# A change to a kernel

A Trainium2 kernel in Tile for eight cores. Each change is traced through the code before it is run; then its result is given, and at the end why.

## The inputs

From the reference program:

~~~python
kernel_name = 'mk_seq_preln_d1_jaxref_r4_b9e82a'
~~~

The reference program's inputs, by name, type and shape, before any split over the cores:

~~~text
L0_attn_qz: bfloat16 [4, 1024, 256]
L0_attn_ternary_factor_u: bfloat16 [1024, 256]
L0_attn_ternary_factor_v: bfloat16 [1024, 256]
L0_ffn_wq: bfloat16 [256, 256]
L0_ffn_wk: bfloat16 [256, 256]
L0_ffn_wv: bfloat16 [256, 256]
L0_ffn_wo: bfloat16 [256, 256]
L0_ffn_w1: bfloat16 [256, 1024]
L0_ffn_w2: bfloat16 [1024, 256]
L0_ffn_w3: bfloat16 [256, 1024]
L0_ffn_attn_norm_w: bfloat16 [256]
L0_ffn_ff_norm_w: bfloat16 [256]
L0_ffn_moe_norm_w: bfloat16 [256]
L0_ffn_router_w: bfloat16 [256, 8]
L0_ffn_ew1: bfloat16 [8, 256, 256]
L0_ffn_ew2: bfloat16 [8, 256, 256]
L0_ffn_ew3: bfloat16 [8, 256, 256]
~~~

## The kernel

This version passes the check below. Parts that the changes do not touch are left out, as marked.

~~~python
import ml_dtypes
import numpy as np
import concourse.bass as bass
from concourse import mybir
from concourse.replica_groups import get_cc_xor_peer_info
BF = mybir.dt.bfloat16
F32 = mybir.dt.float32
ACTF = mybir.ActivationFunctionType
OP = mybir.AluOpType
AX = mybir.AxisListType
EPS = 1e-5
NEG = -30000.0
SAFE = (75.0 / (0.25 * 256.0 * 1.03)) ** 2
def input_shard_spec():
    return {
        "L0_attn_qz": (("core_a", "core_b"), None, None),
        "L0_attn_ternary_factor_u": ("hbm", None),
        "L0_attn_ternary_factor_v": ("hbm", None),
    }
def _tables():
    kc = np.zeros((128, 1024), np.float32)
    qc = np.zeros((2, 128, 512), np.float32)
    for i in range(4):
        kc[32 * i + 16, :] = 1.0
        for j in range(4):
            kc[32 * i + 17 + j, 512 + 128 * j : 512 + 128 * (j + 1)] = 1.0
            qc[0, 32 * i + 17 + j, 128 * j : 128 * (j + 1)] = NEG
    mask = np.where(np.arange(128)[None, :] > np.arange(128)[:, None], NEG, 0.0)
    b16 = ml_dtypes.bfloat16
    return kc, qc.astype(b16), mask.astype(b16)
def kernel(tc, ins, outs):
# ... lines 32 to 43 left out
    with ExitStack() as es:
        sb = es.enter_context(tc.sbuf_pool(name="sb", bufs=1))
        wk = es.enter_context(tc.sbuf_pool(name="wk", bufs=4))
        ps_ctx = tc.psum_pool(name="ps", bufs=1)
        ps = ps_ctx.__enter__()
        def psF():
            return ps.tile([128, 1024], F32, name="F", tag="F", bufs=3)
        def psT():
            return ps.tile([128, 8, 128], BF, name="T", tag="F", bufs=3)
        def psT_f32():
            return ps.tile([128, 512], F32, name="Tf", tag="F", bufs=3)
        def psA():
            return ps.tile([128, 512], F32, name="A", tag="A", bufs=1)
        def psB():
            return ps.tile([128, 512], F32, name="B", tag="B", bufs=1)
        half = nc.sync.partition_id() % 2
        xl = sb.tile([128, 8, 256], BF, name="xl")
        xv = x[0].rearrange("(j two p) d -> two p j d", two=2, p=128)
        uf = sb.tile([128, 4, 256], BF, name="uf")
        vf = sb.tile([128, 4, 256], BF, name="vf")
# ... lines 64 to 68 left out
        recv = sb.tile([128, 8, 256], BF, name="recv")
        gath = sb.tile([128, 7, 4, 256], BF, name="gath")
        ident = sb.tile([128, 128], BF, name="ident")
# ... lines 72 to 74 left out
        mhalf = sb.tile([128, 4], F32, name="mhalf")
        nc.vector.memset(mhalf[:], -0.5)
        def rsqrt(o, i, scale, n):
            nc.gpsimd.tensor_scalar(o, i, scale, EPS, OP.mult, OP.add)
            nc.gpsimd.tensor_tensor(o, o, mhalf[:, 0:n], OP.pow)
        def ln_stats(src, mv):
            st = wk.tile([128, 6], F32, name="bn")
            nc.vector.bn_stats(out=st[:], in_=src)
            nc.vector.bn_aggr(out=mv, in_=st[:])
        fT = {}
        fTt = sb.tile([128, 2, 2, 512], BF, name="fTt", tag="r12")
        for nm, src in (("u", uf), ("v", vf)):
# ... lines 87 to 93 left out
        z = sb.tile([128, 8, 256], BF, name="z", tag="r4")
        mv1 = sb.tile([128, 8, 2], F32, name="mv1")
        rs1 = sb.tile([128, 8], F32, name="rs1")
        nm1 = sb.tile([128, 8], F32, name="nm1")
        zT = sb.tile([128, 2, 1024], BF, name="zT", tag="r5")
# ... lines 99 to 118 left out
        def late(ins_):
            tc.add_manual_dep(ins_.ins, xd.ins.name,
                              mybir.DependencyInfo(mybir.DependencyClass.Sync, mybir.DependencyReason.DATA),
                              reason="weights after the tokens")
        def wload(name, k, n, t=None):
            if t is None:
                t = sb.tile([128, k, n], BF, name="w_" + name)
            late(nc.sync.dma_start(out=t[:, :, :], in_=ins["L0_ffn_" + name].rearrange("(k p) n -> p k n", p=128)))
            return t
        wqk = sb.tile([128, 2, 2, 256], BF, name="wqk", tag="r14")
# ... lines 129 to 132 left out
        kc = sb.tile([128, 512], BF, name="kc")
        late(nc.sync.dma_start(out=kc[:], in_=kc_d[:]))
        kb = sb.tile([128, 1], F32, name="kb")
        late(nc.sync.dma_start(out=kb[:], in_=kb_d[:]))
        qc = sb.tile([128, 512], BF, name="qc")
        late(nc.sync.dma_start(out=qc[:], in_=qc_d[bass.ds(half, 1)].rearrange("o p q -> (o p) q")))
        cmask = sb.tile([128, 128], BF, name="cmask")
        late(nc.sync.dma_start(out=cmask[:], in_=mk_d[:]))
        bones = sb.tile([128, 128], F32, name="bones")
        late(nc.sync.dma_start(out=bones[:], in_=bo_d[:]))
        identf = sb.tile([128, 128], F32, name="identf")
        late(nc.sync.dma_start(out=identf[:], in_=id_d[:]))
        ew = {}
        for nm in ("ew1", "ew3", "ew2"):
            t = sb.tile([128, 8, 2, 256], BF, name=nm)
            late(nc.sync.dma_start(out=t[:], in_=ins["L0_ffn_" + nm].rearrange("e (k p) n -> p e k n", p=128)))
            ew[nm] = t
        wop = sb.tile([128, 4, 256], BF, name="wop")
# ... lines 151 to 155 left out
        for nm in ("attn_norm_w", "ff_norm_w", "moe_norm_w"):
            t = sb.tile([128, 256], BF, name=nm)
            late(nc.sync.dma_start(out=t[:], in_=ins["L0_ffn_" + nm][:].partition_broadcast(128)))
            nw[nm] = t
        wqp = sb.tile([128, 2, 16, 32], BF, name="wqp")
        wkp = sb.tile([128, 2, 16, 32], BF, name="wkp")
# ... lines 162 to 166 left out
        def evict(o, i):
            cnt[0] += 1
            if cnt[0] % 2:
                nc.vector.tensor_copy(o, i)
            else:
                nc.scalar.copy(out=o, in_=i)
        UT = sb.tile([128, 4, 1024], BF, name="UT", tag="r1")
        VT = sb.tile([128, 4, 1024], BF, name="VT", tag="r2")
        Ut = sb.tile([128, 4, 8, 128], BF, name="Ut", tag="r3")
        Vt = sb.tile([128, 4, 8, 128], BF, name="Vt", tag="r9")
        def proj(dst, nm, hp, eng):
            F = psF()
            for n in range(2):
                for k in range(2):
                    nc.tensor.matmul(F[:, n * 512 : (n + 1) * 512], lhsT=fT[nm][:, k, hp * 128 : (hp + 1) * 128],
                                     rhs=zT[:, k, n * 512 : (n + 1) * 512], start=(k == 0), stop=(k == 1))
            if eng == "a":
                nc.scalar.copy(out=dst[:, hp, :], in_=F[:])
            else:
                nc.vector.tensor_copy(dst[:, hp, :], F[:])
        def projN(dst, nm, hp):
            F = psF()
            for t in range(8):
                for k in range(2):
                    nc.tensor.matmul(F[:, t * 128 : (t + 1) * 128], lhsT=zT[:, k, t * 128 : (t + 1) * 128],
                                     rhs=fT[nm][:, k, hp * 128 : (hp + 1) * 128], start=(k == 0), stop=(k == 1))
            nc.vector.tensor_copy(dst[:, hp, :, :].rearrange("p t r -> p (t r)"), F[:])
        v1T = sb.tile([128, 4, 1024], BF, name="v1T", tag="r7")
        v2T = sb.tile([128, 4, 1024], BF, name="v2T", tag="r8")
        part1 = sb.tile([128, 1024], F32, name="part1", tag="r6")
        pairs = []
        for hp in range(4):
            for ti, th in enumerate((1, 0)):
                order = (0, 2, 4, 6) if ti == 0 else (4, 6, 0, 2)
                for pos, st in enumerate(order):
                    pairs.append((hp, th, st, ti, pos))
        live, sgT, acc = {}, {}, {}
        def do_F(p, j):
            hp, th, st, ti, pos = pairs[p]
            F = psF()
# ... lines 207 to 211 left out
            if j == 0:
                live[p] = wk.tile([128, 2, 2, 512], BF, name="sg", tag="sg", bufs=4)
            sg = live[p]
            nc.scalar.activation(sg[:, j, :, :].rearrange("p a t -> p (a t)"), F[:], ACTF.Sigmoid, scale=1.0 / 1024.0)
            if j == 1:
                t = wk.tile([128, 2, 2, 4, 128], BF, name="sgT", tag="sgT", bufs=3)
# ... lines 218 to 220 left out
        def do_v2(p):
            hp, th, st, ti, pos = pairs[p]
            if pos == 0:
                acc["v2"] = psA()
            A = acc["v2"]
            for j in range(2):
                for a in range(2):
                    nc.tensor.matmul(A[a * 64 : (a + 1) * 64, :], lhsT=Ut[:, hp, st + j, a * 64 : a * 64 + 64],
                                     rhs=live[p][:, j, a, :], start=(pos == 0 and j == 0), stop=(pos == 3 and j == 1))
            if pos == 3:
                nc.vector.tensor_copy(v2T[:, hp, th * 512 : (th + 1) * 512], A[:])
        def do_v1(p):
# ... lines 233 to 235 left out
            B = acc["v1"]
# ... lines 237 to 248 left out
        Gs = sb.tile([128, 8, 256], BF, name="Gs", tag="r10")
        xg = sb.tile([128, 8, 256], F32, name="xg", tag="r11")
        xr = xg
        x2 = sb.tile([128, 8, 256], F32, name="x2", tag="r1")
        def do_G(t0):
            G = ps.tile([128, 2, 256], F32, name="G", tag="F", bufs=3)
            for i in range(2):
                n = 0
                for src, fac in ((v1T, uf), (v2T, vf)):
                    for hp in range(4):
                        nc.tensor.matmul(G[:, i, :], lhsT=src[:, hp, (t0 + i) * 128 : (t0 + i + 1) * 128],
                                         rhs=fac[:, hp, :], start=(n == 0), stop=(n == 7))
                        n += 1
            sl = slice(t0, t0 + 2)
            nc.scalar.activation(Gs[:, sl, :], G[:], ACTF.Copy, scale=1.0 / 1024.0)
            dst, addend = (x2, xr) if t0 < 4 else (xg, xl)
            nc.vector.scalar_tensor_tensor(out=dst[:, sl, :], in0=G[:], scalar=1.0 / 1024.0, in1=addend[:, sl, :],
                                           op0=OP.mult, op1=OP.add)
        def send(src_q):
            for arm in tc.SwitchCoreId([mybir.EngineType.Pool]):
                pr = get_cc_xor_peer_info(arm.logical, 1, node_id_4=arm.node_id_4)
                cc.remote_dma(recv[:, 4 * (1 - src_q) : 4 * (1 - src_q) + 4, :], Gs[:, 4 * src_q : 4 * src_q + 4, :],
                              remote_sem=cc.sems[src_q], pid=pr.peer_pid, routing_id=pr.peer_routing_id,
                              dma_engine_mask=pr.peer_dma_mask)
        flag = sb.tile([128, 1], mybir.dt.int32, name="flag")
        gsum = sb.tile([128, 4], F32, name="gsum")
        def bound():
            for g in range(4):
                gq = psT_f32()
                for w, wt in enumerate((wqp, wkp)):
                    for k in range(2):
                        wg = wt[:, k, 4 * g : 4 * g + 4, :].rearrange("p h d -> p (h d)")
                        nc.tensor.matmul(gq[:, w * 128 : (w + 1) * 128], lhsT=wg, rhs=wg, start=(k == 0), stop=(k == 1))
                gm = wk.tile([128, 128], F32, name="gm", tag="gm", bufs=1)
                nc.vector.tensor_tensor(gm[:], gq[:, 0:128], bones[:], OP.mult)
                nc.vector.tensor_tensor(gm[:], gm[:], gq[:, 128:256], OP.mult)
                nc.vector.tensor_reduce(gsum[:, g : g + 1], gm[:], AX.X, OP.add)
            gq = psT_f32()
            nc.tensor.matmul(gq[:, 0:4], lhsT=bones[:], rhs=gsum[:], start=True, stop=True)
            gmx = sb.tile([128, 1], F32, name="gmx")
            nc.vector.tensor_reduce(gmx[:], gq[:, 0:4], AX.X, OP.max)
            gq = psT_f32()
            nc.tensor.matmul(gq[0:1, 0:128], lhsT=gmx[:], rhs=identf[:], start=True, stop=True)
            nc.vector.tensor_reduce(gmx[0:1, :], gq[0:1, 0:128], AX.X, OP.max)
            nc.vector.tensor_scalar(gmx[0:1, :], gmx[0:1, :], SAFE, None, OP.is_le)
            nc.vector.tensor_scalar(flag[0:1, :], gmx[0:1, :], -1.0, 1.0, OP.mult, OP.add)
        LAG = 3
        NP = len(pairs)
        extra = {}
        for hp in range(1, 4):
            b0 = 8 * (hp - 1)
            extra[b0 + 2] = lambda hp=hp: proj(UT, "u", hp, "v")
            extra[b0 + 3] = lambda hp=hp: proj(VT, "v", hp, "v")
            extra[b0 + 5] = lambda hp=hp: projN(Ut, "u", hp)
            extra[b0 + 6] = lambda hp=hp: projN(Vt, "v", hp)
        extra[NP - 6] = bound
        with tc.manual_schedule(engines={mybir.EngineType.PE, mybir.EngineType.SP}):
            proj(UT, "u", 0, "v")
            proj(VT, "v", 0, "a")
            for p in range(NP + LAG):
                if p < NP:
                    do_F(p, 0)
                    do_F(p, 1)
                if p == 0:
                    projN(Ut, "u", 0)
                if p == 1:
                    projN(Vt, "v", 0)
                if p in extra:
                    extra[p]()
                if p == NP - 1:
                    warm = sb.tile([128, 1], BF, name="warm")
# ... lines 320 to 322 left out
                if p >= LAG:
                    do_v1(p - LAG)
                if p == NP:
                    do_G(4)
                if p == NP + 1:
                    do_G(6)
        w1 = wload("w1", 2, 1024)
        w3 = wload("w3", 2, 1024)
        w2 = wload("w2", 8, 256)
        cc = es.enter_context(
            tc.collective(replica_groups=[list(range(8))], shared_outs=[recv[:], gath[:]], sems=4)
        )
        send(1)
        cc.wait_inc(cc.sems[1], 16, acquire=[recv[:, 0:4, :]])
        for i in range(2):
            nc.gpsimd.tensor_tensor(xr[:, 2 * i : 2 * i + 2, :], xl[:, 2 * i : 2 * i + 2, :],
                                    recv[:, 2 * i : 2 * i + 2, :], OP.add)
        with tc.manual_schedule(engines={mybir.EngineType.PE}):
            do_G(0)
            do_G(2)
        send(0)
        cc.wait_inc(cc.sems[0], 16, acquire=[recv[:, 4:8, :]])
        ps_ctx.__exit__(None, None, None)
        ps = es.enter_context(tc.psum_pool(name="ps2", bufs=1, reuse_waits="tile"))
        def psS():
            return ps.tile([128, 512], F32, name="S", tag="S", bufs=6)
        def psT():
            return ps.tile([128, 8, 128], BF, name="T", tag="S", bufs=6)
        def psA():
            return ps.tile([128, 512], F32, name="A", tag="A", bufs=1)
        def psB():
            return ps.tile([128, 512], F32, name="B", tag="B", bufs=1)
        z2 = sb.tile([128, 8, 256], BF, name="z2", tag="r4")
        z2f = sb.tile([128, 4, 256], F32, name="z2f", tag="r6")
        z2l = sb.tile([128, 4, 256], BF, name="z2l", tag="r13")
        mv2 = sb.tile([128, 8, 2], F32, name="mv2")
        rs2 = sb.tile([128, 8], F32, name="rs2")
        z2T = sb.tile([128, 2, 1024], BF, name="z2T", tag="r5")
        z2lT = sb.tile([128, 2, 512], BF, name="z2lT", tag="r14")
        KT = sb.tile([128, 4, 1024], BF, name="KT", tag="r2")
        QT = sb.tile([128, 4, 512], BF, name="QT", tag="r12")
        vp = sb.tile([128, 8, 16, 32], BF, name="vp", tag="r9")
        nc.gpsimd.memset(vp[:], 1.0)
        nm2 = sb.tile([128, 4], F32, name="nm2")
        zs = [0]
        def ln2(t0):
            sl = slice(t0, t0 + 2)
            if t0 >= 4:
                nc.vector.tensor_tensor(x2[:, sl, :], xg[:, sl, :], recv[:, sl, :], OP.add)
            for t in (t0, t0 + 1):
                ln_stats(x2[:, t, :], mv2[:, t, :])
            rsqrt(rs2[:, sl], mv2[:, sl, 1], 1.0, 2)
            if t0 < 4:
                nc.vector.scalar_tensor_tensor(out=nm2[:, sl], in0=mv2[:, sl, 0], scalar=-1.0, in1=rs2[:, sl],
                                               op0=OP.mult, op1=OP.mult)
            tp = psT()
            for i in range(2):
                t = t0 + i
                nc.vector.tensor_scalar(z2[:, t, :], x2[:, t, :], mv2[:, t, 0:1], rs2[:, t : t + 1],
                                        OP.subtract, OP.mult)
                for k in range(2):
                    nc.tensor.transpose(tp[:, 2 * k + i, :], z2[:, t, k * 128 : (k + 1) * 128], ident[:])
            nc.vector.tensor_copy(z2T[:, :, t0 * 128 : (t0 + 2) * 128],
                                  tp[:, 0:4, :].rearrange("p (k i) s -> p k (i s)", k=2))
            if t0 < 4:
                for t in (t0, t0 + 1):
                    nc.scalar.activation(z2f[:, t, :], x2[:, t, :], ACTF.Identity, bias=nm2[:, t : t + 1],
                                         scale=rs2[:, t : t + 1])
                nc.vector.tensor_tensor(z2l[:, sl, :], z2f[:, sl, :], z2[:, sl, :], OP.subtract)
        def qproj():
            for g in range(4):
                F = psS()
                for k in range(2):
                    nc.tensor.matmul(F[:], lhsT=wqp[:, k, 4 * g : 4 * g + 4, :].rearrange("p h d -> p (h d)"),
                                     rhs=z2T[:, k, 0:512], start=(k == 0), stop=(k == 1))
                nc.vector.tensor_tensor(QT[:, g, :], F[:], qc[:], OP.add)
        def kproj(hh):
            for g in range(4):
                F = psS()
                for k in range(2):
                    nc.tensor.matmul(F[:], lhsT=wkp[:, k, 4 * g : 4 * g + 4, :].rearrange("p h d -> p (h d)"),
                                     rhs=z2T[:, k, hh * 512 : (hh + 1) * 512], start=(k == 0), stop=(k == 1))
                if hh == 0:
                    nc.scalar.activation(KT[:, g, 0:512], F[:], ACTF.Identity, bias=kb[:])
                else:
                    nc.vector.tensor_tensor(KT[:, g, 512:1024], F[:], kc[:], OP.add)
        def vproj(t0):
            F = psS()
            for i in range(2):
                for k in range(2):
                    nc.tensor.matmul(F[:, i * 256 : (i + 1) * 256], lhsT=z2T[:, k, (t0 + i) * 128 : (t0 + i + 1) * 128],
                                     rhs=wv[:, k, :], start=(k == 0), stop=(k == 1))
            nc.scalar.copy(out=vp[:, t0 : t0 + 2, :, 0:16], in_=F[:].rearrange("p (i h d) -> p i h d", i=2, d=16))
        def lowT():
            tp = psT()
            for k in range(2):
                for i in range(4):
                    nc.tensor.transpose(tp[:, 4 * k + i, :], z2l[:, i, k * 128 : (k + 1) * 128], ident[:])
            nc.vector.tensor_copy(z2lT[:], tp[:].rearrange("p (k i) s -> p k (i s)", k=2))
        gbc = sb.tile([128, 8, 512], BF, name="gbc", tag="r8")
        gateb = sb.tile([128, 4, 8], BF, name="gateb")
        def router():
            lg = psS()
            for i in range(4):
                n = 0
                for src in (z2T, z2lT):
                    for k in range(2):
                        nc.tensor.matmul(lg[:, i * 8 : (i + 1) * 8], lhsT=src[:, k, i * 128 : (i + 1) * 128], rhs=rw[:, k, :],
                                         start=(n == 0), stop=(n == 3))
                        n += 1
            lgv = lg[:, 0:32].rearrange("p (i e) -> p i e", e=8)
            lmax = sb.tile([128, 4], F32, name="lmax")
            nc.vector.tensor_reduce(lmax[:], lgv, AX.X, OP.max)
            ev = sb.tile([128, 4, 8], F32, name="ev")
            nc.vector.tensor_tensor(ev[:], lgv, lmax[:].unsqueeze(2).to_broadcast([128, 4, 8]), OP.subtract)
            nc.scalar.activation(ev[:], ev[:], ACTF.Exp)
            esum = sb.tile([128, 4], F32, name="esum")
            nc.vector.tensor_reduce(esum[:], ev[:], AX.X, OP.add)
            nc.vector.reciprocal(esum[:], esum[:])
            top = sb.tile([128, 4, 8], F32, name="top")
            rep = sb.tile([128, 4, 8], F32, name="rep")
            for i in range(4):
                nc.vector.max(out=top[:, i, :], in_=ev[:, i, :])
            nc.vector.memset(top[:, :, 2:8], -5.0)
            for i in range(4):
                nc.vector.match_replace(out=rep[:, i, :], in_to_replace=top[:, i, :], in_values=ev[:, i, :], imm_value=0.0)
            gate = sb.tile([128, 4, 8], F32, name="gate")
            nc.vector.tensor_tensor(gate[:], ev[:], rep[:], OP.subtract)
            nc.vector.tensor_tensor(gateb[:], gate[:], esum[:].unsqueeze(2).to_broadcast([128, 4, 8]), OP.mult)
        def gates():
            for e in range(8):
                gp = psS()
                for i in range(4):
                    nc.tensor.matmul(gp[:, i * 128 : (i + 1) * 128], lhsT=gateb[:, i, e : e + 1].to_broadcast([128, 128]),
                                     rhs=ident[:], start=True, stop=True)
                nc.scalar.activation(gbc[:, e, :], gp[:], ACTF.Copy, scale=0.5)
        def row_maxima():
            mx = wk.tile([128, 4, 2, 16], F32, name="mx", tag="mx", bufs=1)
            mpad = wk.tile([128, 16, 32], BF, name="mpad", tag="mpad", bufs=1)
            nc.vector.memset(mpad[:], 0.0)
            for j in range(4):
                n = (j + 1) * 128
                for h in range(16):
                    g, i = h // 4, h % 4
                    for w in range(2):
                        F = psS()
                        nc.tensor.matmul(F[:, 0:n], lhsT=QT[32 * i : 32 * i + 32, g, j * 128 : (j + 1) * 128],
                                         rhs=KT[32 * i : 32 * i + 32, g, w * 512 : w * 512 + n],
                                         start=True, stop=(w == 1), tile_position=(32 * i, 0))
                        if w == 0:
                            nc.tensor.matmul(F[:, j * 128 : n], lhsT=ident[:], rhs=cmask[:], start=False, stop=True,
                                             skip_group_check=True)
                        nc.vector.tensor_reduce(mx[:, j, w, h : h + 1], F[:, 0:n], AX.X, OP.max)
                nc.vector.tensor_tensor(mx[:, j, 0, :], mx[:, j, 0, :], mx[:, j, 1, :], OP.max)
                nc.vector.tensor_scalar(mpad[:, :, 16], mx[:, j, 0, :], -1.0, None, OP.mult)
                tp = psT()
                for g in range(4):
                    nc.tensor.transpose(tp[:, g, :], mpad[:, 4 * g : 4 * g + 4, :].rearrange("p h d -> p (h d)"), ident[:])
                nc.vector.tensor_tensor(QT[:, :, j * 128 : (j + 1) * 128], QT[:, :, j * 128 : (j + 1) * 128],
                                        tp[:, 0:4, :], OP.add)
        oT = sb.tile([128, 4, 512], BF, name="oT", tag="r10")
        shuf = [16 + i if i < 16 else i for i in range(32)]
        pvs, Ps = {}, {}
        def att_S(st):
            hf, g, j = st
            q0 = 256 * hf
            lo = max(128 * j, q0)
            n = q0 + 256 - lo
            F = [psS() for _ in range(4)]
            for w in range(2):
                kt = 4 * w + j
                for i in range(4):
                    nc.tensor.matmul(F[i][:, w * 256 : w * 256 + n],
                                     lhsT=KT[32 * i : 32 * i + 32, g, kt * 128 : (kt + 1) * 128],
                                     rhs=QT[32 * i : 32 * i + 32, g, lo : lo + n],
                                     start=True, stop=True, tile_position=(32 * i, 0))
            P = wk.tile([128, 4, 2, 256], BF, name="P", tag="sg", bufs=4)
            for i in range(4):
                nc.scalar.activation(P[:, i, :, 0:n], F[i][:].rearrange("p (w n) -> p w n", w=2)[:, :, 0:n],
                                     ACTF.Exp, scale=0.25)
            if lo == 128 * j:
                nc.gpsimd.affine_select(out=P[:, :, 0, 0:128], in_=P[:, :, 0, 0:128],
                                        pattern=[[0, 4], [1, 128]], compare_op=OP.is_ge, fill=0.0,
                                        base=0, channel_multiplier=-1)
            Ps[st] = P
        def att_PV(st):
            hf, g, j = st
            q0 = 256 * hf
            lo = max(128 * j, q0)
            n = q0 + 256 - lo
            if j == 0:
                pvs[0] = psA()
            pv, P = pvs[0], Ps.pop(st)
            for w in (1, 0):
                kt = 4 * w + j
                for i in range(4):
                    nc.tensor.matmul(pv[32 * i : 32 * i + 32, lo - q0 : 256], lhsT=vp[:, kt, 4 * g + i, :],
                                     rhs=P[:, i, w, 0:n], start=(j == 0 and w == 1), stop=True,
                                     tile_position=(0, 32 * i), skip_group_check=True)
            if j == 2 * hf + 1:
                sm = wk.tile([128, 256], F32, name="sm", tag="sm", bufs=2)
                nc.vector.stream_shuffle(sm[:], pv[:, 0:256], shuf)
                rc = wk.tile([128, 256], F32, name="rc", tag="rc", bufs=2)
                nc.vector.reciprocal(rc[:], sm[:])
                nc.vector.tensor_tensor(oT[:, g, q0 : q0 + 256], pv[:, 0:256], rc[:], OP.mult)
        def rms_scale(src):
            junk = wk.tile([128, 256], BF, name="junk", tag="junk", bufs=2)
            ss = wk.tile([128, 1], F32, name="ss", tag="ss", bufs=4)
            nc.scalar.activation(junk[:], src, ACTF.Square, accum_out=ss[:])
            rs = wk.tile([128, 1], F32, name="rs", tag="rs", bufs=4)
            rsqrt(rs[:], ss[:], 1.0 / 256.0, 1)
            return rs
        def glu(wa, wb, rhs, dst):
            H = [psS(), psS()]
            for w, wt in enumerate((wa, wb)):
                for m in range(2):
                    for k in range(2):
                        nc.tensor.matmul(H[w][:, m * 256 : (m + 1) * 256], lhsT=wt(k, m), rhs=rhs(k),
                                         start=(k == 0), stop=(k == 1))
            th_ = wk.tile([128, 2, 256], BF, name="th_", tag="th_", bufs=2)
            nc.scalar.activation(th_[:].rearrange("p m n -> p (m n)"), H[0][:], ACTF.Tanh, scale=0.5)
            am = wk.tile([128, 2, 256], BF, name="am", tag="am", bufs=2)
            hv = [h[:].rearrange("p (m n) -> p m n", m=2) for h in H]
            nc.vector.scalar_tensor_tensor(out=am[:], in0=th_[:], scalar=1.0, in1=hv[0], op0=OP.add, op1=OP.mult)
            nc.vector.tensor_tensor(dst, am[:], hv[1], OP.mult)
        base = sb.tile([128, 4, 256], F32, name="base", tag="r11")
        hfl = sb.tile([128, 4, 256], F32, name="hfl", tag="r7")
        hb = sb.tile([128, 4, 256], BF, name="hb", tag="r13")
        hT = sb.tile([128, 2, 512], BF, name="hT", tag="r14")
        fg = sb.tile([128, 8, 512], BF, name="fg", tag="r3")
        ob = sb.tile([128, 4, 256], BF, name="ob")
        g2s, mos = {}, {}
        def exp_H(hf, e):
            q0 = 256 * hf
            gg = wk.tile([128, 2, 256], BF, name="gg", tag="gg", bufs=2)
            glu(lambda k, m: ew["ew1"][:, e, k, m * 128 : (m + 1) * 128],
                lambda k, m: ew["ew3"][:, e, k, m * 128 : (m + 1) * 128],
                lambda k: z2T[:, k, q0 : q0 + 256], gg[:])
            g2 = wk.tile([128, 2, 256], BF, name="g2", tag="g2", bufs=3)
            nc.gpsimd.tensor_tensor(g2[:], gg[:], gbc[:, e : e + 1, q0 : q0 + 256].to_broadcast([128, 2, 256]), OP.mult)
            g2s[hf, e] = g2
        def exp_O(hf, e):
            if e == 0:
                mos[0] = psB()
            mo, g2 = mos[0], g2s.pop((hf, e))
            for m in range(2):
                for i in range(2):
                    nc.tensor.matmul(mo[:, i * 256 : (i + 1) * 256], lhsT=g2[:, m, i * 128 : (i + 1) * 128],
                                     rhs=ew["ew2"][:, e, m, :], start=(e == 0 and m == 0 and i == 0),
                                     stop=(e == 7 and m == 1), skip_group_check=True)
            if e == 7:
                ms = wk.tile([128, 2, 256], F32, name="ms", tag="ms", bufs=1)
                nc.vector.tensor_copy(ms[:].rearrange("p i n -> p (i n)"), mo[:])
                for i in range(2):
                    t = 2 * hf + i
                    rs = rms_scale(ms[:, i, :])
                    nc.vector.scalar_tensor_tensor(out=base[:, t, :], in0=ms[:, i, :], scalar=rs[:],
                                                   in1=nw["moe_norm_w"][:], op0=OP.mult, op1=OP.mult)
                    nc.gpsimd.tensor_tensor(base[:, t, :], base[:, t, :], x2[:, t, :], OP.add)
        def dense_a(hf):
            q0 = 256 * hf
            ao = psS()
            for i in range(2):
                t = 2 * hf + i
                for g in range(4):
                    nc.tensor.matmul(ao[:, i * 256 : (i + 1) * 256], lhsT=oT[:, g, t * 128 : (t + 1) * 128],
                                     rhs=wop[:, g, :], start=(g == 0), stop=(g == 3))
                rs = rms_scale(ao[:, i * 256 : (i + 1) * 256])
                tm = wk.tile([128, 256], F32, name="tm", tag="tm", bufs=2)
                nc.vector.scalar_tensor_tensor(out=tm[:], in0=ao[:, i * 256 : (i + 1) * 256], scalar=rs[:],
                                               in1=nw["attn_norm_w"][:], op0=OP.mult, op1=OP.mult)
                nc.vector.tensor_tensor(hb[:, t, :], tm[:], z2f[:, t, :], OP.add)
                nc.gpsimd.tensor_tensor(hfl[:, t, :], tm[:], z2f[:, t, :], OP.add)
                nc.gpsimd.tensor_tensor(base[:, t, :], base[:, t, :], hfl[:, t, :], OP.add)
        def dense_t(hf):
            q0 = 256 * hf
            tp = psT()
            for i in range(2):
                for k in range(2):
                    nc.tensor.transpose(tp[:, 2 * k + i, :], hb[:, 2 * hf + i, k * 128 : (k + 1) * 128], ident[:])
            nc.vector.tensor_copy(hT[:, :, q0 : q0 + 256], tp[:, 0:4, :].rearrange("p (k i) s -> p k (i s)", k=2))
        def dense_h(hf, u):
            q0 = 256 * hf
            glu(lambda k, m: w1[:, k, (2 * u + m) * 128 : (2 * u + m + 1) * 128],
                lambda k, m: w3[:, k, (2 * u + m) * 128 : (2 * u + m + 1) * 128],
                lambda k: hT[:, k, q0 : q0 + 256], fg[:, 2 * u : 2 * u + 2, q0 : q0 + 256])
        def dense_o(hf, i):
            if i == 0:
                mos[1] = psB()
            fo = mos[1]
            t = 2 * hf + i
            for m in range(8):
                nc.tensor.matmul(fo[:, i * 256 : (i + 1) * 256], lhsT=fg[:, m, t * 128 : (t + 1) * 128],
                                 rhs=w2[:, m, :], start=(m == 0), stop=(m == 7))
            rs = wk.tile([128, 1], F32, name="rs", tag="rs", bufs=4)
            junk = wk.tile([128, 256], BF, name="junk", tag="junk", bufs=2)
            ss = wk.tile([128, 1], F32, name="ss", tag="ss", bufs=4)
            nc.scalar.activation(junk[:], fo[:, i * 256 : (i + 1) * 256], ACTF.Square, scale=0.5, accum_out=ss[:])
            rsqrt(rs[:], ss[:], 1.0 / 256.0, 1)
            tm = wk.tile([128, 256], F32, name="tm", tag="tm", bufs=2)
            nc.vector.scalar_tensor_tensor(out=tm[:], in0=fo[:, i * 256 : (i + 1) * 256], scalar=rs[:],
                                           in1=ffh[:], op0=OP.mult, op1=OP.mult)
            nc.vector.tensor_tensor(ob[:, t, :], tm[:], base[:, t, :], OP.add)
        ffh = sb.tile([128, 256], F32, name="ffh")
        nc.gpsimd.tensor_scalar(ffh[:], nw["ff_norm_w"][:], 0.5, None, OP.mult)
        ov = out.rearrange("b (j two p) d -> b two p j d", two=2, p=128)
        def gather(hf):
            sl = slice(2 * hf, 2 * hf + 2)
            total = 0
            for arm in tc.SwitchCoreId([mybir.EngineType.Pool]):
                r = arm.logical % 8
                if r:
                    pr = get_cc_xor_peer_info(arm.logical, r, node_id_4=arm.node_id_4)
                    cc.remote_dma(gath[:, r - 1, sl, :], ob[:, sl, :], remote_sem=cc.sems[2 + hf], pid=pr.peer_pid,
                                  routing_id=pr.peer_routing_id, dma_engine_mask=pr.peer_dma_mask)
                else:
                    n = sum(get_cc_xor_peer_info(arm.logical, q, node_id_4=arm.node_id_4).peer_dma_mask.bit_count()
                            for q in range(1, 8))
                    cc.wait_inc(cc.sems[2 + hf], n, acquire=[gath[:, :, sl, :]])
        ex = [(hf, e) for hf in (1, 0) for e in range(8)]
        done = [0]
        def expert_unit():
            n = done[0]
            done[0] += 1
            if n < 16:
                exp_H(*ex[n])
            if 1 <= n <= 16:
                exp_O(*ex[n - 1])
        pe = {mybir.EngineType.PE}
        with tc.manual_schedule(engines=pe):
            ln2(0)
            ln2(2)
            lowT()
            qproj()
            kproj(0)
# ... lines 658 to 660 left out
            gates()
            for _ in range(3):
                expert_unit()
            ln2(4)
            expert_unit()
            ln2(6)
            expert_unit()
            kproj(1)
            vproj(4)
            vproj(6)
        unsafe = nc.values_load(flag[0:1, 0:1], engines=[mybir.EngineType.PE, mybir.EngineType.DVE],
                                min_val=0, max_val=1)
        with tc.If(unsafe):
            row_maxima()
        steps1 = [(1, g, j) for g in range(4) for j in range(4)]
        steps0 = [(0, g, j) for g in range(4) for j in range(2)]
        with tc.manual_schedule(engines=pe):
            for n, st in enumerate(steps1):
                att_S(st)
                if n % 4 != 3:
                    expert_unit()
# ... lines 682 to 695 left out
            att_S(steps0[7])
            dense_o(1, 0)
            att_PV(steps0[6])
            dense_o(1, 1)
            att_PV(steps0[7])
        gather(1)
        with tc.manual_schedule(engines=pe):
# ... lines 703 to 706 left out
            for i in range(2):
                dense_o(0, i)
        gather(0)
        is0 = nc.sync.partition_id() == 0
        with tc.If(is0):
            for hf in (1, 0):
                sl = slice(2 * hf, 2 * hf + 2)
                nc.sync.dma_start(out=ov[0, 0][:, sl, :], in_=ob[:, sl, :])
                for r in range(1, 8):
                    nc.sync.dma_start(out=ov[r // 2, r % 2][:, sl, :], in_=gath[:, r - 1, sl, :])
~~~

## The check

Each version is built for the chip and then run in the instruction-level simulator with its race detector on. The run must end, and the outputs must be finite and agree with the reference within bounds. A version can fail by a data race, a semaphore race, a deadlock, NaN or inf, wrong values, a read of memory that it has not written, or a refusal by the build. The simulator fills memory that was never written with NaN and refuses most reads of bytes that still belong to an earlier tile. Tile gives a tile its slot at its first write; tiles of one tag take their slots in the order in which the code first writes them, while other ready work may be reordered; a deadlock over slots is found when the kernel is built.

## Change 1, to the kernel above

~~~diff
--- before.py
+++ after.py
@@ -191,6 +191,8 @@
                     nc.tensor.matmul(F[:, t * 128 : (t + 1) * 128], lhsT=zT[:, k, t * 128 : (t + 1) * 128],
                                      rhs=fT[nm][:, k, hp * 128 : (hp + 1) * 128], start=(k == 0), stop=(k == 1))
             nc.vector.tensor_copy(dst[:, hp, :, :].rearrange("p t r -> p (t r)"), F[:])
+        def natT(dst, src, hp):
+            nc.sync.dma_start_transpose(out=dst[:, hp, :, :], in_=src[:, hp, :])
         v1T = sb.tile([128, 4, 1024], BF, name="v1T", tag="r7")
         v2T = sb.tile([128, 4, 1024], BF, name="v2T", tag="r8")
         part1 = sb.tile([128, 1024], F32, name="part1", tag="r6")
@@ -272,26 +274,30 @@
                               dma_engine_mask=pr.peer_dma_mask)
         flag = sb.tile([128, 1], mybir.dt.int32, name="flag")
         gsum = sb.tile([128, 4], F32, name="gsum")
-        def bound():
-            for g in range(4):
+        gmx = sb.tile([128, 1], F32, name="gmx")
+        def bound(st):
+            if st < 2:
+                for g in (2 * st, 2 * st + 1):
+                    gq = psT_f32()
+                    for w, wt in enumerate((wqp, wkp)):
+                        for k in range(2):
+                            wg = wt[:, k, 4 * g : 4 * g + 4, :].rearrange("p h d -> p (h d)")
+                            nc.tensor.matmul(gq[:, w * 128 : (w + 1) * 128], lhsT=wg, rhs=wg, start=(k == 0),
+                                             stop=(k == 1))
+                    gm = wk.tile([128, 128], F32, name="gm", tag="gm", bufs=2)
+                    nc.vector.tensor_tensor(gm[:], gq[:, 0:128], bones[:], OP.mult)
+                    nc.vector.tensor_tensor(gm[:], gm[:], gq[:, 128:256], OP.mult)
+                    nc.vector.tensor_reduce(gsum[:, g : g + 1], gm[:], AX.X, OP.add)
+            elif st == 2:
                 gq = psT_f32()
-                for w, wt in enumerate((wqp, wkp)):
-                    for k in range(2):
-                        wg = wt[:, k, 4 * g : 4 * g + 4, :].rearrange("p h d -> p (h d)")
-                        nc.tensor.matmul(gq[:, w * 128 : (w + 1) * 128], lhsT=wg, rhs=wg, start=(k == 0), stop=(k == 1))
-                gm = wk.tile([128, 128], F32, name="gm", tag="gm", bufs=1)
-                nc.vector.tensor_tensor(gm[:], gq[:, 0:128], bones[:], OP.mult)
-                nc.vector.tensor_tensor(gm[:], gm[:], gq[:, 128:256], OP.mult)
-                nc.vector.tensor_reduce(gsum[:, g : g + 1], gm[:], AX.X, OP.add)
-            gq = psT_f32()
-            nc.tensor.matmul(gq[:, 0:4], lhsT=bones[:], rhs=gsum[:], start=True, stop=True)
-            gmx = sb.tile([128, 1], F32, name="gmx")
-            nc.vector.tensor_reduce(gmx[:], gq[:, 0:4], AX.X, OP.max)
-            gq = psT_f32()
-            nc.tensor.matmul(gq[0:1, 0:128], lhsT=gmx[:], rhs=identf[:], start=True, stop=True)
-            nc.vector.tensor_reduce(gmx[0:1, :], gq[0:1, 0:128], AX.X, OP.max)
-            nc.vector.tensor_scalar(gmx[0:1, :], gmx[0:1, :], SAFE, None, OP.is_le)
-            nc.vector.tensor_scalar(flag[0:1, :], gmx[0:1, :], -1.0, 1.0, OP.mult, OP.add)
+                nc.tensor.matmul(gq[:, 0:4], lhsT=bones[:], rhs=gsum[:], start=True, stop=True)
+                nc.vector.tensor_reduce(gmx[:], gq[:, 0:4], AX.X, OP.max)
+            else:
+                gq = psT_f32()
+                nc.tensor.matmul(gq[0:1, 0:128], lhsT=gmx[:], rhs=identf[:], start=True, stop=True)
+                nc.vector.tensor_reduce(gmx[0:1, :], gq[0:1, 0:128], AX.X, OP.max)
+                nc.vector.tensor_scalar(gmx[0:1, :], gmx[0:1, :], SAFE, None, OP.is_le)
+                nc.vector.tensor_scalar(flag[0:1, :], gmx[0:1, :], -1.0, 1.0, OP.mult, OP.add)
         LAG = 3
         NP = len(pairs)
         extra = {}
@@ -299,9 +305,13 @@
             b0 = 8 * (hp - 1)
             extra[b0 + 2] = lambda hp=hp: proj(UT, "u", hp, "v")
             extra[b0 + 3] = lambda hp=hp: proj(VT, "v", hp, "v")
-            extra[b0 + 5] = lambda hp=hp: projN(Ut, "u", hp)
-            extra[b0 + 6] = lambda hp=hp: projN(Vt, "v", hp)
-        extra[NP - 6] = bound
+            if hp == 2:
+                extra[b0 + 5] = lambda hp=hp: natT(Ut, UT, hp)
+            else:
+                extra[b0 + 5] = lambda hp=hp: projN(Ut, "u", hp)
+            extra[b0 + 6] = lambda hp=hp: natT(Vt, VT, hp)
+        for st, p in enumerate((25, 26, 27, 28)):
+            extra[p] = lambda st=st: bound(st)
         with tc.manual_schedule(engines={mybir.EngineType.PE, mybir.EngineType.SP}):
             proj(UT, "u", 0, "v")
             proj(VT, "v", 0, "a")
@@ -330,12 +340,14 @@
         w3 = wload("w3", 2, 1024)
         w2 = wload("w2", 8, 256)
         cc = es.enter_context(
-            tc.collective(replica_groups=[list(range(8))], shared_outs=[recv[:], gath[:]], sems=4)
+            tc.collective(replica_groups=[list(range(8))], shared_outs=[recv[:], gath[:]], sems=5)
         )
+        unsafe = nc.values_load(flag[0:1, 0:1], engines=[mybir.EngineType.PE, mybir.EngineType.DVE],
+                                min_val=0, max_val=1)
         send(1)
         cc.wait_inc(cc.sems[1], 16, acquire=[recv[:, 0:4, :]])
         for i in range(2):
-            nc.gpsimd.tensor_tensor(xr[:, 2 * i : 2 * i + 2, :], xl[:, 2 * i : 2 * i + 2, :],
+            nc.vector.tensor_tensor(xr[:, 2 * i : 2 * i + 2, :], xl[:, 2 * i : 2 * i + 2, :],
                                     recv[:, 2 * i : 2 * i + 2, :], OP.add)
         with tc.manual_schedule(engines={mybir.EngineType.PE}):
             do_G(0)
@@ -365,16 +377,13 @@
         nc.gpsimd.memset(vp[:], 1.0)
         nm2 = sb.tile([128, 4], F32, name="nm2")
         zs = [0]
-        def ln2(t0):
+        def ln2_stats(t0):
             sl = slice(t0, t0 + 2)
-            if t0 >= 4:
-                nc.vector.tensor_tensor(x2[:, sl, :], xg[:, sl, :], recv[:, sl, :], OP.add)
             for t in (t0, t0 + 1):
                 ln_stats(x2[:, t, :], mv2[:, t, :])
             rsqrt(rs2[:, sl], mv2[:, sl, 1], 1.0, 2)
-            if t0 < 4:
-                nc.vector.scalar_tensor_tensor(out=nm2[:, sl], in0=mv2[:, sl, 0], scalar=-1.0, in1=rs2[:, sl],
-                                               op0=OP.mult, op1=OP.mult)
+        def ln2_z(t0):
+            sl = slice(t0, t0 + 2)
             tp = psT()
             for i in range(2):
                 t = t0 + i
@@ -382,13 +391,22 @@
                                         OP.subtract, OP.mult)
                 for k in range(2):
                     nc.tensor.transpose(tp[:, 2 * k + i, :], z2[:, t, k * 128 : (k + 1) * 128], ident[:])
+            if t0 < 4:
+                nc.vector.scalar_tensor_tensor(out=nm2[:, sl], in0=mv2[:, sl, 0], scalar=-1.0, in1=rs2[:, sl],
+                                               op0=OP.mult, op1=OP.mult)
             nc.vector.tensor_copy(z2T[:, :, t0 * 128 : (t0 + 2) * 128],
                                   tp[:, 0:4, :].rearrange("p (k i) s -> p k (i s)", k=2))
-            if t0 < 4:
-                for t in (t0, t0 + 1):
-                    nc.scalar.activation(z2f[:, t, :], x2[:, t, :], ACTF.Identity, bias=nm2[:, t : t + 1],
-                                         scale=rs2[:, t : t + 1])
-                nc.vector.tensor_tensor(z2l[:, sl, :], z2f[:, sl, :], z2[:, sl, :], OP.subtract)
+        def ln2_low(t0):
+            sl = slice(t0, t0 + 2)
+            for t in (t0, t0 + 1):
+                nc.scalar.activation(z2f[:, t, :], x2[:, t, :], ACTF.Identity, bias=nm2[:, t : t + 1],
+                                     scale=rs2[:, t : t + 1])
+            nc.vector.tensor_tensor(z2l[:, sl, :], z2f[:, sl, :], z2[:, sl, :], OP.subtract)
+        def ln2_peer(t0):
+            sl = slice(t0, t0 + 2)
+            nc.vector.tensor_tensor(x2[:, sl, :], xg[:, sl, :], recv[:, sl, :], OP.add)
+            ln2_stats(t0)
+            ln2_z(t0)
         def qproj():
             for g in range(4):
                 F = psS()
@@ -449,8 +467,8 @@
             gate = sb.tile([128, 4, 8], F32, name="gate")
             nc.vector.tensor_tensor(gate[:], ev[:], rep[:], OP.subtract)
             nc.vector.tensor_tensor(gateb[:], gate[:], esum[:].unsqueeze(2).to_broadcast([128, 4, 8]), OP.mult)
-        def gates():
-            for e in range(8):
+        def gates(es_):
+            for e in es_:
                 gp = psS()
                 for i in range(4):
                     nc.tensor.matmul(gp[:, i * 128 : (i + 1) * 128], lhsT=gateb[:, i, e : e + 1].to_broadcast([128, 128]),
@@ -481,7 +499,6 @@
                 nc.vector.tensor_tensor(QT[:, :, j * 128 : (j + 1) * 128], QT[:, :, j * 128 : (j + 1) * 128],
                                         tp[:, 0:4, :], OP.add)
         oT = sb.tile([128, 4, 512], BF, name="oT", tag="r10")
-        shuf = [16 + i if i < 16 else i for i in range(32)]
         pvs, Ps = {}, {}
         def att_S(st):
             hf, g, j = st
@@ -520,11 +537,13 @@
                                      rhs=P[:, i, w, 0:n], start=(j == 0 and w == 1), stop=True,
                                      tile_position=(0, 32 * i), skip_group_check=True)
             if j == 2 * hf + 1:
-                sm = wk.tile([128, 256], F32, name="sm", tag="sm", bufs=2)
-                nc.vector.stream_shuffle(sm[:], pv[:, 0:256], shuf)
-                rc = wk.tile([128, 256], F32, name="rc", tag="rc", bufs=2)
-                nc.vector.reciprocal(rc[:], sm[:])
-                nc.vector.tensor_tensor(oT[:, g, q0 : q0 + 256], pv[:, 0:256], rc[:], OP.mult)
+                pT = wk.tile([128, 8, 32], F32, name="pT", tag="pT", bufs=2)
+                nc.vector.transpose(pT[:].rearrange("p c r -> p (c r)"), pv[:, 0:256])
+                rc = wk.tile([128, 8], F32, name="rc", tag="rc", bufs=2)
+                nc.vector.reciprocal(rc[:], pT[:, :, 16])
+                oN = wk.tile([128, 8, 32], BF, name="oN", tag="oN", bufs=2)
+                nc.vector.tensor_tensor(oN[:], pT[:], rc[:].unsqueeze(2).to_broadcast([128, 8, 32]), OP.mult)
+                nc.vector.transpose(oT[:, g, q0 : q0 + 256], oN[:].rearrange("p c r -> p (c r)"))
         def rms_scale(src):
             junk = wk.tile([128, 256], BF, name="junk", tag="junk", bufs=2)
             ss = wk.tile([128, 1], F32, name="ss", tag="ss", bufs=4)
@@ -551,13 +570,17 @@
         hT = sb.tile([128, 2, 512], BF, name="hT", tag="r14")
         fg = sb.tile([128, 8, 512], BF, name="fg", tag="r3")
         ob = sb.tile([128, 4, 256], BF, name="ob")
-        g2s, mos = {}, {}
+        ggs, g2s, mos = {}, {}, {}
         def exp_H(hf, e):
             q0 = 256 * hf
-            gg = wk.tile([128, 2, 256], BF, name="gg", tag="gg", bufs=2)
+            gg = wk.tile([128, 2, 256], BF, name="gg", tag="gg", bufs=3)
             glu(lambda k, m: ew["ew1"][:, e, k, m * 128 : (m + 1) * 128],
                 lambda k, m: ew["ew3"][:, e, k, m * 128 : (m + 1) * 128],
                 lambda k: z2T[:, k, q0 : q0 + 256], gg[:])
+            ggs[hf, e] = gg
+        def exp_G(hf, e):
+            q0 = 256 * hf
+            gg = ggs.pop((hf, e))
             g2 = wk.tile([128, 2, 256], BF, name="g2", tag="g2", bufs=3)
             nc.gpsimd.tensor_tensor(g2[:], gg[:], gbc[:, e : e + 1, q0 : q0 + 256].to_broadcast([128, 2, 256]), OP.mult)
             g2s[hf, e] = g2
@@ -581,15 +604,15 @@
                     nc.gpsimd.tensor_tensor(base[:, t, :], base[:, t, :], x2[:, t, :], OP.add)
         def dense_a(hf):
             q0 = 256 * hf
-            ao = psS()
             for i in range(2):
                 t = 2 * hf + i
+                ao = psS()
                 for g in range(4):
-                    nc.tensor.matmul(ao[:, i * 256 : (i + 1) * 256], lhsT=oT[:, g, t * 128 : (t + 1) * 128],
+                    nc.tensor.matmul(ao[:, 0:256], lhsT=oT[:, g, t * 128 : (t + 1) * 128],
                                      rhs=wop[:, g, :], start=(g == 0), stop=(g == 3))
-                rs = rms_scale(ao[:, i * 256 : (i + 1) * 256])
+                rs = rms_scale(ao[:, 0:256])
                 tm = wk.tile([128, 256], F32, name="tm", tag="tm", bufs=2)
-                nc.vector.scalar_tensor_tensor(out=tm[:], in0=ao[:, i * 256 : (i + 1) * 256], scalar=rs[:],
+                nc.vector.scalar_tensor_tensor(out=tm[:], in0=ao[:, 0:256], scalar=rs[:],
                                                in1=nw["attn_norm_w"][:], op0=OP.mult, op1=OP.mult)
                 nc.vector.tensor_tensor(hb[:, t, :], tm[:], z2f[:, t, :], OP.add)
                 nc.gpsimd.tensor_tensor(hfl[:, t, :], tm[:], z2f[:, t, :], OP.add)
@@ -607,69 +630,78 @@
                 lambda k, m: w3[:, k, (2 * u + m) * 128 : (2 * u + m + 1) * 128],
                 lambda k: hT[:, k, q0 : q0 + 256], fg[:, 2 * u : 2 * u + 2, q0 : q0 + 256])
         def dense_o(hf, i):
-            if i == 0:
-                mos[1] = psB()
-            fo = mos[1]
+            fo = psS()
             t = 2 * hf + i
             for m in range(8):
-                nc.tensor.matmul(fo[:, i * 256 : (i + 1) * 256], lhsT=fg[:, m, t * 128 : (t + 1) * 128],
+                nc.tensor.matmul(fo[:, 0:256], lhsT=fg[:, m, t * 128 : (t + 1) * 128],
                                  rhs=w2[:, m, :], start=(m == 0), stop=(m == 7))
             rs = wk.tile([128, 1], F32, name="rs", tag="rs", bufs=4)
             junk = wk.tile([128, 256], BF, name="junk", tag="junk", bufs=2)
             ss = wk.tile([128, 1], F32, name="ss", tag="ss", bufs=4)
-            nc.scalar.activation(junk[:], fo[:, i * 256 : (i + 1) * 256], ACTF.Square, scale=0.5, accum_out=ss[:])
+            nc.scalar.activation(junk[:], fo[:, 0:256], ACTF.Square, scale=0.5, accum_out=ss[:])
             rsqrt(rs[:], ss[:], 1.0 / 256.0, 1)
             tm = wk.tile([128, 256], F32, name="tm", tag="tm", bufs=2)
-            nc.vector.scalar_tensor_tensor(out=tm[:], in0=fo[:, i * 256 : (i + 1) * 256], scalar=rs[:],
+            nc.vector.scalar_tensor_tensor(out=tm[:], in0=fo[:, 0:256], scalar=rs[:],
                                            in1=ffh[:], op0=OP.mult, op1=OP.mult)
             nc.vector.tensor_tensor(ob[:, t, :], tm[:], base[:, t, :], OP.add)
         ffh = sb.tile([128, 256], F32, name="ffh")
         nc.gpsimd.tensor_scalar(ffh[:], nw["ff_norm_w"][:], 0.5, None, OP.mult)
         ov = out.rearrange("b (j two p) d -> b two p j d", two=2, p=128)
-        def gather(hf):
-            sl = slice(2 * hf, 2 * hf + 2)
-            total = 0
+        def gather(hf, a, b, q):
+            sl = slice(2 * hf + a, 2 * hf + b)
+            sem = cc.sems[2 + q]
             for arm in tc.SwitchCoreId([mybir.EngineType.Pool]):
                 r = arm.logical % 8
                 if r:
                     pr = get_cc_xor_peer_info(arm.logical, r, node_id_4=arm.node_id_4)
-                    cc.remote_dma(gath[:, r - 1, sl, :], ob[:, sl, :], remote_sem=cc.sems[2 + hf], pid=pr.peer_pid,
+                    cc.remote_dma(gath[:, r - 1, sl, :], ob[:, sl, :], remote_sem=sem, pid=pr.peer_pid,
                                   routing_id=pr.peer_routing_id, dma_engine_mask=pr.peer_dma_mask)
                 else:
                     n = sum(get_cc_xor_peer_info(arm.logical, q, node_id_4=arm.node_id_4).peer_dma_mask.bit_count()
                             for q in range(1, 8))
-                    cc.wait_inc(cc.sems[2 + hf], n, acquire=[gath[:, :, sl, :]])
+                    cc.wait_inc(sem, n, acquire=[gath[:, :, sl, :]])
         ex = [(hf, e) for hf in (1, 0) for e in range(8)]
         done = [0]
         def expert_unit():
             n = done[0]
             done[0] += 1
+            if 2 <= n <= 17:
+                exp_O(*ex[n - 2])
             if n < 16:
                 exp_H(*ex[n])
-            if 1 <= n <= 16:
-                exp_O(*ex[n - 1])
+                exp_G(*ex[n])
         pe = {mybir.EngineType.PE}
+        with tc.manual_schedule(engines={mybir.EngineType.PE, mybir.EngineType.DVE}):
+            ln2_stats(0)
+            ln2_stats(2)
+            ln2_z(0)
+            ln2_z(2)
+            ln2_low(0)
+            qproj()
+            ln2_low(2)
         with tc.manual_schedule(engines=pe):
-            ln2(0)
-            ln2(2)
+            kproj(0)
+            exp_H(1, 0)
             lowT()
-            qproj()
-            kproj(0)
             router()
             vproj(0)
             vproj(2)
-            gates()
-            for _ in range(3):
-                expert_unit()
-            ln2(4)
+            exp_H(1, 1)
+            done[0] = 2
+            gates(range(0, 4))
+            exp_G(1, 0)
+            exp_G(1, 1)
             expert_unit()
-            ln2(6)
+            gates(range(4, 8))
+            expert_unit()
+            ln2_peer(4)
+            expert_unit()
+            ln2_peer(6)
             expert_unit()
             kproj(1)
             vproj(4)
             vproj(6)
-        unsafe = nc.values_load(flag[0:1, 0:1], engines=[mybir.EngineType.PE, mybir.EngineType.DVE],
-                                min_val=0, max_val=1)
+            expert_unit()
         with tc.If(unsafe):
             row_maxima()
         steps1 = [(1, g, j) for g in range(4) for j in range(4)]
@@ -677,8 +709,9 @@
         with tc.manual_schedule(engines=pe):
             for n, st in enumerate(steps1):
                 att_S(st)
-                if n % 4 != 3:
-                    expert_unit()
+                if n % 4 != 3 or n == 3:
+                    if done[0] < 18:
+                        expert_unit()
                 if n:
                     att_PV(steps1[n - 1])
             att_S(steps0[0])
@@ -698,19 +731,20 @@
             att_PV(steps0[6])
             dense_o(1, 1)
             att_PV(steps0[7])
-        gather(1)
+        gather(1, 0, 2, 0)
         with tc.manual_schedule(engines=pe):
             dense_a(0)
             dense_t(0)
             for u in range(4):
                 dense_h(0, u)
-            for i in range(2):
-                dense_o(0, i)
-        gather(0)
+            dense_o(0, 0)
+        gather(0, 0, 1, 1)
+        with tc.manual_schedule(engines=pe):
+            dense_o(0, 1)
+        gather(0, 1, 2, 2)
         is0 = nc.sync.partition_id() == 0
         with tc.If(is0):
-            for hf in (1, 0):
-                sl = slice(2 * hf, 2 * hf + 2)
+            for sl in (slice(2, 4), slice(0, 1), slice(1, 2)):
                 nc.sync.dma_start(out=ov[0, 0][:, sl, :], in_=ob[:, sl, :])
                 for r in range(1, 8):
                     nc.sync.dma_start(out=ov[r // 2, r % 2][:, sl, :], in_=gath[:, r - 1, sl, :])
~~~

### Trace

1. The diff in order.
- `natT`: new SP transposing DMA, `src[:, hp, :]` to `dst[:, hp, :, :]`.
- `bound` split into four stages; `gmx` hoisted; `gm` gets 2 buffers.
- `extra`: `natT` for Ut at hp 2 and for Vt at hp 1, 2, 3; bound at p = 25 to 28.
- Collective: 5 semaphores; `values_load` moved up; `xr` add moved from Pool to DVE.
- `ln2` split into stats, z, low and peer; `gates` takes a range.
- `att_PV`: shuffle replaced by two 32×32 DVE transposes.
- `exp_H` split into H and G; `gg` 3 buffers.
- `dense_a` takes one `psS` per token tile; `dense_o` moves from tag B to tag S.
- `gather` takes a row range and semaphore index; three gathers.
- Expert order and output slices altered.

2. Does `natT` give what `projN` gave? `proj` writes `UT[r, hp, token]` from fT as stationary operand and zT as moving. `projN` writes `Ut[s, hp, t, r]` with zT as stationary. Both are the same product rounded to BF. The source is [128 r, 1024 (t s)] and the destination is [128 s, 8 t, 128 r], the same element under a blockwise transpose. It is a 2-byte dtype, 128 partitions, SBUF destination, issued from SP, all within the limits of the Trainium skill's DMA page. The values agree.

3. Is the source written first? For hp=1, b0=0: VT at p=3, `natT` Vt at p=6. For hp=2, b0=8: UT at 10, VT at 11, `natT` at 13 and 14. For hp=3, b0=16: VT at 19, `natT` at 22, Ut by `projN` at 21. Pairs of hp begin at p = 8·hp, so hp 3 begins at 24, after 22. Tile tracks the DVE copy to the DMA and the DMA to the matmul. SP order holds: each `natT` waits for a DVE copy whose matmuls stand earlier on PE. The sgT lines of `do_F` are left out, partly; nothing printed makes an earlier PE instruction need a later SP one.

4. Do slots hand over safely? `x2` takes UT's slot (r1) and KT takes VT's (r2). Both are first written after the pair loop, and the release depends on all accessors, the DMA reads included. A second transposing stream would corrupt data by the DMA page, but the added one is on `nc.sync`; Tile serializes different transposing streams in any case.

5. `bound`: NP = 4·2·4 = 32. Projection keys end at 22, so 25 to 28 collide with none. `st=st` binds each stage. Stage 0 writes gsum columns 0, 1; stage 1 columns 2, 3; stage 2 reads all four and writes `gmx[:]`; stage 3 reads `gmx[:]`, then overwrites row 0 and writes `flag[0:1]`. In each gq bank the w=0 group closes before the w=1 group starts. Nothing is read unwritten.

6. `unsafe` is loaded after stage 3, on PE and DVE. Could that wait cycle? The flag needs only matmuls earlier on PE. `row_maxima` issues only `nc.tensor` and `nc.vector` work, the same two engines, and nothing rewrites flag. It closes.

7. The `xr` add on DVE reads recv rows 0:4. The `acquire=[recv[:, 0:4, :]]` of the Pool wait is the recorded write, and Tile puts a wait between Pool and DVE. xl and recv are BF with an F32 output. `do_G(0)` reads xr later, also as a DVE input. Legal and ordered.

8. ln2 under PE and DVE order. DVE: stats(0), stats(2), z2 for t=0, 1, nm2, z2T copy, the same for t=2, 3, z2l(0), four QT adds, z2l(2). PE: four transposes, four transposes, eight qproj matmuls. The z2T copy waits for transposes whose z2 writes precede it on DVE. z2l(0) waits for ACT, which needs nm2 and rs2, both earlier. rs2 comes from Pool, which may first sit in the wait on `sems[0]`; the peer's `send(0)` needs only its own Gs 0:4, so no ring forms. S tiles: tp, tp, four F, exactly 6.

9. Peer rows: `ln2_peer` writes x2, then stats, then z. nm2 is skipped for t0 ≥ 4, and ln2_low is never called for them. mv2 and rs2 are written first for each row.

10. Experts. `exp_H(1, 0)` reads z2T columns 256:512, written by ln2_z(2). `exp_G(1,0)` and `exp_G(1,1)` follow gates 0 to 3. Calls then run n=2 (O0, H2, G2; gbc row 2 is ready), gates 4 to 7, n=3, ln2_peer(4), n=4, ln2_peer(6), n=5, n=6. In the steps1 loop 13 trips qualify and the guard lets n=7 to 17 through, 11 calls. n=17 does exp_O of (0,7), so all 16 finish.

11. Can gg or g2 stall for ever? gg holds (1,0) and (1,1) together, of 3. At n=2, O0 frees a g2 before G2 takes the third; later trips hold two or three. Bank B: O(1,7) at n=9 copies `mo` out, and O(0,0) at n=10 takes the next psB. `base` takes xg's slot (r11) at n=9, after ln2_peer(6) has read xg. No cycle.

12. att_PV. pv[32i+r, 32c+s] becomes pT[32i+s, c, r], since the Trainium skill's VectorE page gives independently transposed 32×32 blocks. vp columns 16 to 31 are ones, so r=16 carries the denominator of query s. rc is [128, 8], broadcast over r. The second transpose returns oT[32i+r, 32c+s]. Rows 16 to 31 become about 1, as sum times reciprocal of sum did before.

13. Is every pv element written? For hf=1, j=0 has lo=256 and covers 0:256 in all four quadrants; j=3 covers 128:256. For hf=0, j=0 covers 0:256 too. Denominators are positive exponent sums. The PSUM read is F32 to F32, the second transpose BF to BF in SBUF, and neither writes PSUM. Whether the instruction takes 4-byte elements the Trainium skill does not say; this stays a small build risk.

14. Space: sm to pT is even; rc falls from 2048 bytes to 64; oN adds 1024, gg 1024, gm 512. Growth is about 0.6 KiB per partition. PSUM stays 6+1+1 = 8 banks.

15. `dense_a` takes one S tile per token tile and `dense_o` one per call, written and read in columns 0:256 only. ACT and DVE consume them from earlier data; att_S's four tiles are freed by ACT's Exp. No slot waits on a later PE instruction.

16. Gathers use sems[2], [3], [4], within 5, each once. The generator's own `q` does not change `sem`, computed beforehand. n sums mask bits, independent of the row count, and 128 partitions remain. Rows are 2:4, 0:1, 1:2; each send follows the `ob` write of its rows, and core 0 acquires the same slice. dense_o(0, 1) writes ob row 1 while row 0 is being sent: disjoint. The output loop covers all four rows once. Other cores send without needing anything from core 0's arm of the gather, so its Pool waits end.

17. Weighing: no certain fault was found. The riskiest new access is the PSUM read by `nc.vector.transpose(pT...)`, closed for layout by the matching transpose into `oT[:, g, q0 : q0 + 256]`, with dtype support the residual doubt. Next is `natT`, closed by its order after `proj` in `extra`. The forecast is a pass.

Verdict before the run: it passes the check (chance of passing: 83 in 100).

### Result

The version passed the check.

## Why change 1 passed

A near version read memory that it had not written, or went out of bounds:

~~~text
concourse.bass_interp.WorkerFailure: Worker process crashed during simulation: 1 (exit code 1), 2 (exit code 1), 4 (exit code 1), 5 (exit code 1), 6 (exit code 1), 7 (exit code 1), 8 (exit code 1)
Worker 1 raised RuntimeError: Attempt to read data for sbuf tensor gbc_2365 (id: 141) accessed memory that's potentially conflicting with
- v2T_255 (line 197, id: 50)
(The other workers' errors are in this exception's `raised`, and on stderr.)
~~~

From that version to this one:

~~~diff
--- before.py
+++ after.py
@@ -571,5 +571,5 @@
         fg = sb.tile([128, 8, 512], BF, name="fg", tag="r3")
         ob = sb.tile([128, 4, 256], BF, name="ob")
-        g2s, mos = {}, {}
+        ggs, g2s, mos = {}, {}, {}
         def exp_H(hf, e):
             q0 = 256 * hf
@@ -578,4 +578,8 @@
                 lambda k, m: ew["ew3"][:, e, k, m * 128 : (m + 1) * 128],
                 lambda k: z2T[:, k, q0 : q0 + 256], gg[:])
+            ggs[hf, e] = gg
+        def exp_G(hf, e):
+            q0 = 256 * hf
+            gg = ggs.pop((hf, e))
             g2 = wk.tile([128, 2, 256], BF, name="g2", tag="g2", bufs=3)
             nc.gpsimd.tensor_tensor(g2[:], gg[:], gbc[:, e : e + 1, q0 : q0 + 256].to_broadcast([128, 2, 256]), OP.mult)
@@ -666,4 +670,5 @@
             if n < 16:
                 exp_H(*ex[n])
+                exp_G(*ex[n])
         pe = {mybir.EngineType.PE}
         with tc.manual_schedule(engines={mybir.EngineType.PE, mybir.EngineType.DVE}):
@@ -685,4 +690,6 @@
             done[0] = 2
             gates(range(0, 4))
+            exp_G(1, 0)
+            exp_G(1, 1)
             expert_unit()
             gates(range(4, 8))
~~~

The easiest place to break was the early expert work. `exp_H(1, 0)` and `exp_H(1, 1)` are now issued before any `gates` call, and only `gates` writes `gbc`.

In the near version `exp_H` still ended with the Pool product that reads `gbc[:, e : e + 1, q0 : q0 + 256]`. For e = 0 this read preceded the first write of `gbc`. Tile gives a slot at the first write, and `gbc` shares tag "r8" with `v2T`. The read therefore met bytes of `v2T`, which is the pair in the message: "gbc_2365" against "v2T_255".

Here the product sits in `exp_G`. `exp_G(1, 0)` and `exp_G(1, 1)` follow `gates(range(0, 4))`, so rows 0 and 1 are traced as written before they are read, and Tile orders ACT's write before Pool's read. Inside `expert_unit`, `exp_G` runs directly after `exp_H`: n = 2 reads row 2, and n = 3 comes after `gates(range(4, 8))`.

In the kernel before the change, `gates()` preceded every `expert_unit()`. The rule, that a tile must be written in traced order before its first read, comes from the check's description and the message.

The trace in hindsight. Step 10 decided it: `exp_G` follows gates 0 to 3, and row 2 is ready at n = 2.

Three steps misread `cc.wait_inc`, which by default executes nothing and holds no engine; accesses to the acquired buffers wait.
- Step 7, "Tile puts a wait between Pool and DVE": the DVE add itself waits for the count.
- Step 8, "may first sit in the wait on `sems[0]`": Pool is not held there.
- Step 16, "so its Pool waits end": there are none; the reads of `gath` wait, and the kernel's end does.

Their conclusions stand. Step 3 leaned on partly unseen `do_F` lines. The pass settles step 13's doubt about a 4-byte DVE transpose for build and simulator; on a chip it is not run.

To carry over. When work is moved ahead of the code that fills a shared-tag tile, check each read inside the moved helper against that tile's first write, and split off the part that must stay behind.
